# A change to a kernel

A Trainium2 kernel in raw Bass. Each change is traced through the code before it is run; then its result is given, and at the end why.

## The inputs

From the reference program:

~~~python
kernel_name = 'mk_gnn_resnorm_d2_gnn_r8_b3f411'
~~~

The reference program's inputs, by name, type and shape:

~~~text
x: float32 [6250, 128]
src: int32 [106250]
dst: int32 [106250]
edge_type_8: int32 [106250]
L0_gnn_W1: float32 [256, 128]
L0_gnn_b1: float32 [128]
L0_gnn_W2: float32 [128, 128]
L0_gnn_b2: float32 [128]
L0_gnn_gamma: float32 [128]
L0_gnn_beta: float32 [128]
L1_gnn_W1: float32 [8, 128, 128]
L1_gnn_root1: float32 [128, 128]
L1_gnn_b1: float32 [128]
L1_gnn_W2: float32 [8, 128, 128]
L1_gnn_root2: float32 [128, 128]
L1_gnn_b2: float32 [128]
L1_gnn_W3: float32 [8, 128, 128]
L1_gnn_root3: float32 [128, 128]
L1_gnn_b3: float32 [128]
L1_gnn_res_w: float32 [128, 128]
L1_gnn_res_b: float32 [128]
~~~

## The kernel

This version passes the check below. Parts that the changes do not touch are left out, as marked.

~~~python
from contextlib import ExitStack, nullcontext
import concourse.bass as bass
from concourse import mybir
ALU = mybir.AluOpType
ACT = mybir.ActivationFunctionType
AX = mybir.AxisListType
F32 = mybir.dt.float32
BF16 = mybir.dt.bfloat16
I32 = mybir.dt.int32
SP, DVE = mybir.EngineType.SP, mybir.EngineType.DVE
P = 128
WINDOW = 16
GROUP = 4
SLOTS = 4
CHUNK = 4 * P
BIG = 2.0 ** 100
SPLIT = 3
EPS = 1e-5
EXP_LIMIT = 30.0
def run_steps(engine, step, count, lag, unroll):
    first = 2 * unroll
    assert lag <= first
    stop = count - count % unroll
    for s in range(first):
        step(s, s % unroll)
    with engine.Fori(first // unroll, stop // unroll) as i:
        for phase in range(unroll):
            step(i * unroll + phase, phase)
    for s in range(stop, count + lag):
        step(s, s % unroll)
def active(s, lag, count):
    return not isinstance(s, int) or 0 <= s - lag < count
def later(s, n):
    return not isinstance(s, int) or s >= n
def build_gnn(nc, x, src, dst, edge_type, w1, b1, w2, b2, gamma, beta, conv_w, conv_root, conv_b, res_w, res_b, out):
    N, D = x.shape
    E = src.shape[0]
    R = conv_w[0].shape[0]
# ... lines 39 to 41 left out
    GROUPS = -(-E // UNIT) * SLOTS
    TILES = GROUPS * GROUP
    BLOCKS = -(-(TILES + GROUP * SLOTS) // P)
    COLS = BLOCKS * P
    CHUNKS = -(-N // CHUNK)
    NP = -(-N // P) * P
# ... lines 48 to 53 left out
    WIDE = next(n for n in range(5, 0, -1) if STATS % n == 0)
    SIDE = 16 * (1 + GROUP)
    def width(c):
        return (LAST if c == CHUNKS - 1 else CHUNK) if isinstance(c, int) else CHUNK
    with ExitStack() as ctx:
        sems = []
        def sb(name, shape, dt=F32):
            return ctx.enter_context(nc.sbuf_tensor(name, shape, dt))
        def sem(name):
            s = ctx.enter_context(nc.semaphore(name))
            sems.append(s)
            return s
        def dram(name, shape, dt=F32):
            return nc.dram_tensor(name, shape, dt).ap()
        p_tab = dram("p_tab", [NP * SPLIT, P], BF16)
        q_tab = dram("q_tab", [NP, P])
        h_tab = dram("h_tab", [NP, P])
        x1_tab = dram("x1_tab", [NP, P])
        rel_tab = dram("rel_tab", [COLS, P], BF16)
# ... lines 73 to 80 stand in the diff
        iota_split = sb("iota_split", [P, 1])
        iota_row = sb("iota_row", [P, P])
        big_mat = sb("big_mat", [P, P])
        negbig_row = sb("negbig_row", [1, P])
        ones_row = sb("ones_row", [1, P])
        wsteps = sb("wsteps", [1, MAX_STEPS])
        w_pq = sb("w_pq", [P, 2 * P])
        w1a = sb("w1a", [P, P])
        b1_rows = sb("b1_rows", [P, P])
        w2m = sb("w2m", [P, P])
        cols = sb("cols", [P, 4 + LAYERS + 1])
        w_all = sb("w_all", [P, (LAYERS + 1) * R * P])
        root_all = sb("root_all", [P, (LAYERS + 1) * P])
        w_cur = sb("w_cur", [P, R * P])
# ... lines 95 to 101 left out
        type_c = sb("type_c", [P, COLS])
# ... lines 103 to 116 left out
            def take(shape, dt=F32, parts=P):
                n = 1
                for k in shape:
                    n *= k
                words = n if dt != BF16 else n // 2
                v = arena[0:parts, at[0]:at[0] + words]
                at[0] += words
                assert at[0] <= 9 * 1024
                if dt != F32:
                    v = v.bitcast(dt)
                names = "abcd"[:len(shape)]
                if len(shape) > 1:
                    v = v.rearrange("p (" + " ".join(names) + ") -> p " + " ".join(names),
                                    **{names[k]: shape[k] for k in range(1, len(shape))})
                return v
            return take
        banks = [ctx.enter_context(nc.psum_tensor(f"bank{i}", [P, 512], F32)) for i in range(8)]
        chain = sem("chain")
        act_chain = sem("act_chain")
        landed = sem("landed")
        landed2 = [sem(f"landed2_{k}") for k in range(2)]
        landed3 = [sem(f"landed3_{k}") for k in range(2)]
        stored = [sem(f"stored_{k}") for k in range(2)]
        stored2 = [sem(f"stored2_{k}") for k in range(2)]
        filled = sem("filled")
# ... lines 142 to 145 left out
        hot_ready, z_done, clamp_ready, recip_ready, g_ready = (sem(n) for n in (
            "hot_ready", "z_done", "clamp_ready", "recip_ready", "g_ready"))
        m_done, scan_done, turned, turned_copied, select_ready, window_done, merged = (sem(n) for n in (
            "m_done", "scan_done", "turned", "turned_copied", "select_ready", "window_done", "merged"))
        stood = sem("stood")
        spread_ready, spread_done, z_copied, scaled = (sem(n) for n in (
# ... lines 152 to 159 left out
        def stand(engine):
            engine.sem_inc(stood, 1)
# ... lines 162 to 168 left out
        take = carve()
# ... lines 170 to 177 left out
        with nc.Block() as block:
            @block.sync
            def _(sp):
                sp.wait_ge(filled, 1)
# ... lines 182 to 188 left out
                sp.dma_start(w_pq[:, P:2 * P], w1[D:2 * D, :]).then_inc(landed2[0], 16)
                sp.dma_start(w1a[:, :], w1[0:D, :]).then_inc(landed2[0], 16)
                sp.dma_start(w2m[:, :], w2).then_inc(landed2[0], 16)
                sp.dma_start(b1_rows[:, :], b1.rearrange("(a n) -> a n", a=1).to_broadcast([P, P])).then_inc(landed3[0], 16)
                with nc.allow_non_contiguous_dma("one value per partition"):
                    for k, vec in enumerate([b2, gamma, beta, res_b] + list(conv_b)):
                        sp.dma_start(cols[:, k:k + 1], vec.rearrange("(n a) -> n a", a=1)).then_inc(landed3[0], 16)
                for k in range(LAYERS):
                    sp.dma_start(w_all[:, k * R * P:(k + 1) * R * P].rearrange("p (r n) -> p r n", n=P),
                                 conv_w[k].rearrange("r d n -> d r n")).then_inc(landed3[0], 16)
                    sp.dma_start(root_all[:, k * P:(k + 1) * P], conv_root[k]).then_inc(landed3[0], 16)
                sp.dma_start(resw_sb[:, :], res_w).then_inc(landed3[0], 16)
                sp.wait_ge(landed3[0], 16 * (6 + 3 * LAYERS))
                sp.wait_ge(scan_done, 1)
                with nc.allow_non_contiguous_dma("rows of 256 bytes"):
                    sp.dma_start(reset_tab.rearrange("(a q) e -> q a e", q=P), reset_bf).then_inc(stored[0], 16)
                sp.wait_ge(stored[0], 16)
# ... lines 206 to 211 stand in the diff
                link(pool.iota(iota_p[:, :], pattern=[[0, 1]], base=0, channel_multiplier=1,
                               allow_small_or_imprecise_dtypes=True))
                link(pool.iota(iota_row[:, :], pattern=[[1, P]], base=0, channel_multiplier=0,
                               allow_small_or_imprecise_dtypes=True))
                link(pool.iota(wsteps[:, :], pattern=[[WINDOW, MAX_STEPS]], base=WINDOW, channel_multiplier=0,
                               allow_small_or_imprecise_dtypes=True))
                pool.memset(ones_row[:, :], 1.0)
                pool.memset(negbig_row[:, :], -BIG)
                pool.memset(big_mat[:, :], BIG)
                pool.memset(shift[:, :], 0.0)
                pool.memset(cols[:, 4 + LAYERS:5 + LAYERS], 0.0)
                pool.memset(w_all[:, LAYERS * R * P:(LAYERS + 1) * R * P], 0.0)
# ... lines 224 to 226 left out
            def _(dve):
# ... lines 228 to 231 left out
                dve.drain().then_inc(filled, 1)
# ... lines 233 to 250 left out
                nc.vector.tensor_scalar(iota_split[:, :], iota_p[:, :], 0.0, None, ALU.mult).then_inc(hot_ready, 1)
                dve.wait_ge(z_done, 1)
# ... lines 253 to 262 left out
                nc.vector.tensor_copy(passes_i[:, 1:2], facts_row[:, 0:1]).then_inc(hot_ready, 1)
                dve.wait_ge(z_done, 2)
                nc.vector.tensor_copy(facts[:, :], banks[0][:, 0:4])
                for k in range(1, WINDOW):
                    link(nc.vector.scalar_tensor_tensor(out=iota_split[:, :], in0=iota_p[:, :], scalar=float(SPLIT * k),
                                                        in1=iota_split[:, :], op0=ALU.is_ge, op1=ALU.add))
                dve.wait_ge(landed2[0], 48)
                nc.vector.tensor_tensor(w_pq[:, 0:P], w1a[:, :], w_pq[:, P:2 * P], ALU.subtract)
                nc.vector.tensor_scalar(w2m[:, :], w2m[:, :], -2.0, None, ALU.mult)
                for n, table in enumerate((src_c, type_c, last_c)):
# ... lines 273 to 284 stand in the diff
                for k in range(2):
                    last = nc.tensor.transpose(banks[0][0:1, k * P:(k + 1) * P], pair[:, k:k + 1], ident[:, :])
                last.then_inc(z_done, 1)
                pe.wait_ge(hot_ready, 2)
                nc.tensor.matmul(banks[0][:, 0:4], ones_row[0:1, :], facts_row[:, :], start=True, stop=True).then_inc(z_done, 1)
                for n, table in enumerate((src_f, type_f, lasts)):
                    for a in range(BLOCKS):
                        last = nc.tensor.transpose(banks[1 + 2 * n + a // GROUP][:, (a % GROUP) * P:(a % GROUP + 1) * P],
                                                   table[:, a, :], ident[:, :])
                        if a in (GROUP - 1, BLOCKS - 1):
                            last.then_inc(m_done, 1)
        block_end()
        take = carve()
# ... lines 298 to 301 left out
        def window_tables(sweeps=None, by_edge=False):
            def guard(engine):
                return engine.If(sweeps > 1) if sweeps is not None else nullcontext()
            with nc.Block() as block:
                @block.sync
                def _(sp):
                    with guard(sp):
                        sp.wait_ge(scan_done, 1)
                        with nc.allow_non_contiguous_dma("rows of 256 bytes"):
                            sp.dma_start(rel_tab.rearrange("(a q) e -> q a e", q=P), rel_bf).then_inc(stored[0], 16)
                        sp.wait_ge(stored[0], 16)
                        stand(sp)
                @block.vector
                def _(dve):
                    with guard(dve):
# ... lines 317 to 337 left out
                        dve.wait_ge(m_done, 1)
# ... lines 339 to 349 left out
                        link(nc.vector.scalar_tensor_tensor(out=work, in0=type_c[:, :], scalar=float(WINDOW), in1=rel_c,
                                                            op0=ALU.mult, op1=ALU.add))
                        link(nc.vector.scalar_tensor_tensor(out=work, in0=work, scalar=1.0, in1=inside,
                                                            op0=ALU.add, op1=ALU.mult))
                        nc.vector.tensor_scalar(key_rn[:, :], work, -1.0, None, ALU.add)
                @block.tensor
                def _(pe):
                    with guard(pe):
                        pe.wait_ge(hot_ready, 1)
                        for a in range(BLOCKS):
                            nc.tensor.transpose(banks[a // GROUP][:, (a % GROUP) * P:(a % GROUP + 1) * P], rel[:, a, :],
                                                ident[:, :])
                            last = nc.tensor.transpose(banks[2 + a // GROUP][0:1, (a % GROUP) * P:(a % GROUP + 1) * P],
                                                       base_f[:, a:a + 1], ident[:, :])
                        last.then_inc(m_done, 1)
# ... lines 365 to 399 stand in the diff
            @block.tensor
            def _(pe):
# ... lines 402 to 412 stand in the diff
                        n = width(d) // P
                        pe.wait_ge(turned_copied, d + 1)
                        if later(d, 2):
# ... lines 416 to 458 stand in the diff
                    dve.wait_ge(chain, link_at + 1)
                    nc.vector.tensor_copy(parts[:, :, 0, :], left).then_inc(chain, 1)
                    dve.wait_ge(chain, link_at + 2)
                    nc.vector.tensor_tensor(left, left, parts[:, :, 0, :], ALU.subtract).then_inc(chain, 1)
                    dve.wait_ge(chain, link_at + 3)
                    nc.vector.tensor_copy(parts[:, :, 1, :], left).then_inc(chain, 1)
                    dve.wait_ge(chain, link_at + 4)
                    nc.vector.tensor_tensor(left, left, parts[:, :, 1, :], ALU.subtract).then_inc(chain, 1)
                    dve.wait_ge(chain, link_at + 5)
                    nc.vector.tensor_copy(parts[:, :, 2, :], left).then_inc(m_done, 1)
                run_steps(dve, step, CHUNKS, 0, 2)
        block_end()
        take = carve()
        rel_ring = take([SLOTS, GROUP * P], BF16, WINDOW * SPLIT)
        reset_ring = take([SLOTS, GROUP * P], BF16)
        p_ring = take([SLOTS * GROUP, P], BF16, WINDOW * SPLIT)
# ... lines 475 to 508 left out
        def edge_sweep():
            with nc.Block() as block:
                @block.gpsimd
                def _(pool):
                    gather_rows(pool, q_tab, z_done)
                @block.sync
                def _(sp):
                    def step(s, k):
                        if active(s, 0, GROUPS):
                            if later(s, SLOTS):
                                sp.wait_ge(z_done, s - SLOTS + 1)
                            sp.dma_start(rel_ring[:, k, :], rel_flat[None, bass.ds(s * (GROUP * P), GROUP * P)]
                                         .to_broadcast([WINDOW * SPLIT, GROUP * P])).then_inc(side_landed[k], 16)
                            for t, b in enumerate(tile_bases(SP, s)):
                                sp.dma_start(p_ring[:, k * GROUP + t, :], p_tab[bass.ds(b * SPLIT, WINDOW * SPLIT), :]
                                             ).then_inc(side_landed[k], 16)
                        if k % 2 == 0 and active(s, 2, GROUPS):
                            j, q = s - 2, 1 - k // 2
                            if later(j, SLOTS):
                                sp.wait_ge(scan_done, j - 2)
                            sp.dma_start(reset_ring[:, 2 * q:2 * q + 2, :], reset_flat[None, bass.ds(j * (GROUP * P), 2 * GROUP * P)]
                                         .rearrange("a (g e) -> a g e", g=2).to_broadcast([P, 2, GROUP * P])
                                         ).then_inc(reset_landed[q], 16)
# ... lines 532 to 535 left out
                def _(pe):
                    def step(s, k):
                        b, c = k % 2, (k + 1) % 2
                        if active(s, 5, GROUPS):
# ... lines 540 to 543 left out
                            for t in range(GROUP):
                                last = nc.tensor.transpose(banks[5][:, t * P:(t + 1) * P],
                                                           scanned[:, c, t * P:(t + 1) * P], ident[:, :])
                            last.then_inc(turned, 1)
                        if active(s, 6, GROUPS):
# ... lines 549 to 558 left out
                            for t in range(GROUP):
                                nc.tensor.matmul(best[:, t * WINDOW:(t + 1) * WINDOW], scanned_t[:, b, t, :],
                                                 select[:, b, t, 0, :], start=False, stop=True, skip_group_check=True)
                                last = nc.tensor.matmul(
                                    banks[6 + b][0:R, (GROUP + t) * WINDOW:(GROUP + t + 1) * WINDOW],
                                    type_now[:, b, t, :], select[:, b, t, 1, :], start=False, stop=True,
                                    skip_group_check=True)
                            last.then_inc(window_done, 1)
                        if active(s, 1, GROUPS):
# ... lines 568 to 572 left out
                            for t in range(GROUP):
# ... lines 574 to 576 left out
                                last = nc.tensor.matmul(banks[slot][:, t * P:(t + 1) * P], p_ring[:, slot * GROUP + t, :],
                                                        hot[:, c, t * P:(t + 1) * P], start=False, stop=True,
                                                        skip_group_check=True)
# ... lines 580 to 619 left out
                def _(dve):
                    def step(s, k):
# ... lines 622 to 629 left out
                        if active(s, 3, GROUPS):
                            j = s - 3
                            dve.wait_ge(recip_ready, j + 1)
                            if later(j, 2):
                                dve.wait_ge(m_done, j - 1)
# ... lines 635 to 637 left out
                        if active(s, 4, GROUPS):
                            j, q = s - 4, k // 2
                            dve.wait_ge(m_done, j + 1)
                            dve.wait_ge(reset_landed[q], (j // SLOTS + 1) * 16 if isinstance(j, int) else (j - k) * 4 + 16)
                            if later(j, 2):
                                dve.wait_ge(turned, j - 1)
                            nc.vector.tensor_tensor_scan(scanned[:, b, :], reset_ring[:, k, :], banks[4][:, :],
                                                         0.0, ALU.add, ALU.max).then_inc(scan_done, 1)
                        if active(s, 0, GROUPS):
                            side_here(dve, s, k)
                            if later(s, 2):
                                dve.wait_ge(z_done, s - 1)
                            nc.vector.tensor_scalar(hot[:, b, :], rel_ring[:, k, :], iota_split[0:WINDOW * SPLIT, :], None,
                                                    ALU.is_equal).then_inc(hot_ready, 1)
                        if active(s, 5, GROUPS):
# ... lines 653 to 659 stand in the diff
                                keys[:, bass.ds(j * GROUP, GROUP), :, None].to_broadcast([P, GROUP, 2, WINDOW]),
                                ALU.is_equal).then_inc(select_ready, 1)
                        if active(s, 7, GROUPS):
                            j = s - 7
                            dve.wait_ge(window_done, j + 1)
                            at = j * (2 * GROUP)
                            for t, w in enumerate(tile_bases(DVE, j)):
                                if later(j, 1) or t:
                                    dve.wait_ge(merged, at + 2 * t)
                                nc.vector.tensor_tensor(acc[:, bass.ds(w, WINDOW)], acc[:, bass.ds(w, WINDOW)],
                                                        banks[6 + c][:, t * WINDOW:(t + 1) * WINDOW], ALU.max).then_inc(merged, 1)
                                nc.vector.tensor_tensor(cnt[:, bass.ds(w, WINDOW)], cnt[:, bass.ds(w, WINDOW)],
                                                        banks[6 + c][0:R, (GROUP + t) * WINDOW:(GROUP + t + 1) * WINDOW],
                                                        ALU.add).then_inc(merged, 1)
                    run_steps(dve, step, GROUPS, 7, SLOTS)
            block_end()
        type_now = take([2, GROUP, R])
# ... lines 677 to 681 left out
        take = carve()
# ... lines 683 to 687 left out
        with nc.Block() as block:
            @block.sync
            def _(sp):
                sp.wait_ge(spread_ready, 1)
                with nc.allow_non_contiguous_dma("rows of 48 bytes"):
                    sp.dma_start(fac_tab.rearrange("(t p) m -> p t m", p=P),
                                 factor_parts.rearrange("p t c r -> p t (c r)")).then_inc(stored[0], 16)
                sp.wait_ge(stored[0], 16)
            @block.tensor
            def _(pe):
                for t in range(NP // P):
                    last = nc.tensor.transpose(banks[0][:, t * R:(t + 1) * R], cnt[:, t * P:(t + 1) * P], ident[0:R, 0:R])
                last.then_inc(turned, 1)
            @block.vector
            def _(dve):
# ... lines 703 to 713 left out
                def part(s, k):
# ... lines 715 to 721 left out
                    for g in range(WIDE):
                        last = nc.vector.bn_stats(stats[:, bass.ds(s * WIDE + g, 1), :],
# ... lines 724 to 738 left out
            def _(act):
                act.wait_ge(hot_ready, 1)
                nc.scalar.activation(mv[:, 3:4], mv[:, 2:3], ACT.Sqrt).then_inc(z_copied, 1)
                link = linker(act, act_chain)
                link(nc.scalar.copy(w_cur[:, :], w_all[:, 0:R * P]))
                link(nc.scalar.copy(b_cur[:, :], cols[:, 4:5]))
        block_end()
        take = carve()
        y_t = take([2, CHUNK])
        x_rows = take([2, GROUP, P])
# ... lines 749 to 755 left out
        def ln_stats_of(dve, c, k, n):
            for t in range(n):
                last = nc.vector.bn_stats(ln_stats[:, k, t, :], v_rows[:, k, t, :])
            last.then_inc(chain, 1)
            dve.wait_ge(chain, c * 2 + 1)
            stand(dve)
            for t in range(n):
                last = nc.vector.bn_aggr(ln_mv[:, k, t, :], ln_stats[:, k, t, :])
            last.then_inc(chain, 1)
            dve.wait_ge(chain, c * 2 + 2)
            nc.vector.tensor_scalar(ln_sd[:, k, 0:n], ln_mv[:, k, 0:n, 1], EPS, None, ALU.add).then_inc(hot_ready, 1)
        def ln_apply(dve, c, k, n):
            nc.vector.reciprocal(ln_sd[:, k, 0:n], ln_sd[:, k, 0:n]).then_inc(g_ready, 1)
            dve.wait_ge(g_ready, c + 1)
            for t in range(n):
                last = nc.vector.tensor_scalar(x1_rows[:, k, t, :], v_rows[:, k, t, :], ln_mv[:, k, t, 0:1],
                                               ln_sd[:, k, t:t + 1], ALU.subtract, ALU.mult)
# ... lines 773 to 793 stand in the diff
                        sp.wait_ge(scaled, d + 1)
                        for table, done in ((h_tab, stored), (x1_tab, stored2)):
                            sp.dma_start(table[bass.ds(d * CHUNK, n * P), :].rearrange("(t p) d -> p t d", p=P),
                                         x1_rows[:, k, 0:n, :]).then_inc(done[k], 16)
                run_steps(sp, step, CHUNKS, 2, 2)
                for k in range(2):
                    sp.wait_ge(stored[k], 16 * ((CHUNKS + 1 - k) // 2))
                    sp.wait_ge(stored2[k], 16 * ((CHUNKS + 1 - k) // 2))
            @block.scalar
            def _(act):
                def step(s, k):
                    j = (k + 1) % 2
                    if active(s, 3, CHUNKS):
                        c = s - 3
                        w = width(c)
                        act.wait_ge(m_done, c + 1)
                        if later(c, 2):
                            act.wait_ge(window_done, c - 1)
                        nc.scalar.copy(x1_t[:, j, 0:w], banks[2 + j][:, 0:w]).then_inc(turned_copied, 1)
                    if active(s, 0, CHUNKS):
                        w = width(s)
                        if later(s, 2):
                            act.wait_ge(turned, s - 1)
                        nc.scalar.activation(y_t[:, k, 0:w], acc[:, bass.ds(s * CHUNK, w)], ACT.Identity,
                                             bias=norm[:, 1:2], scale=norm[:, 0:1]).then_inc(clamp_ready, 1)
                    if active(s, 4, CHUNKS):
# ... lines 820 to 825 stand in the diff
                                             bias=cols[:, 3:4]).then_inc(z_copied, 1)
                    if active(s, 1, CHUNKS):
                        act.wait_ge(hot_ready, s)
                        ln_root(act, j, width(s - 1) // P)
                run_steps(act, step, CHUNKS, 4, 2)
            @block.tensor
            def _(pe):
                def step(s, k):
                    j = (k + 1) % 2
                    if active(s, 3, CHUNKS):
                        c = s - 3
                        w = width(c)
                        pe.wait_ge(turned_copied, c + 1)
                        if later(c, 2):
                            pe.wait_ge(z_copied, 2 * c - 2)
# ... lines 841 to 843 left out
                    if active(s, 0, CHUNKS):
                        pe.wait_ge(clamp_ready, s + 1)
                        if later(s, 2):
                            pe.wait_ge(filled, s - 1)
                        for t in range(width(s) // P):
                            last = nc.tensor.transpose(banks[k][:, t * P:(t + 1) * P], y_t[:, k, t * P:(t + 1) * P], ident[:, :])
                        last.then_inc(turned, 1)
                    if active(s, 2, CHUNKS):
                        c = s - 2
                        pe.wait_ge(scaled, c + 1)
                        if later(c, 2):
                            pe.wait_ge(turned_copied, c - 1)
                        for t in range(width(c) // P):
                            last = nc.tensor.transpose(banks[2 + k][:, t * P:(t + 1) * P], x1_rows[:, k, t, :], ident[:, :])
                        last.then_inc(m_done, 1)
                run_steps(pe, step, CHUNKS, 3, 2)
            @block.vector
            def _(dve):
                def step(s, k):
                    j = (k + 1) % 2
                    if active(s, 2, CHUNKS):
                        c = s - 2
                        dve.wait_ge(recip_ready, c + 1)
                        if later(c, 2):
                            dve.wait_ge(stored[k], half16(c, k))
                            dve.wait_ge(stored2[k], half16(c, k))
                            dve.wait_ge(m_done, c - 1)
                        ln_apply(dve, c, k, width(c) // P)
                    if active(s, 1, CHUNKS):
# ... lines 873 to 890 stand in the diff
        fac_ring = take([SLOTS * GROUP, SPLIT * R], BF16, WINDOW)
        hot16 = take([2, GROUP * P], BF16, WINDOW)
        type_sel = take([2, GROUP, 1, R])
        fac_sel = take([2, GROUP, SPLIT * R])
        edge_fac = take([2, GROUP])
        key_now = take([2, GROUP])
        onehot = take([2, GROUP, P])
        z_sb = take([2, 2 * GROUP, R, WINDOW])
        def conv_sweep():
            with nc.Block() as block:
                @block.gpsimd
                def _(pool):
                    gather_rows(pool, h_tab, z_done)
                @block.sync
                def _(sp):
                    def step(s, k):
                        if later(s, SLOTS):
                            sp.wait_ge(m_done, s - SLOTS + 1)
                        sp.dma_start(rel_ring16[:, k, :], rel_flat[None, bass.ds(s * (GROUP * P), GROUP * P)]
                                     .to_broadcast([WINDOW, GROUP * P])).then_inc(side_landed[k], 16)
                        for t, b in enumerate(tile_bases(SP, s)):
                            sp.dma_start(fac_ring[:, k * GROUP + t, :], fac_tab[bass.ds(b, WINDOW), :]
                                         ).then_inc(side_landed[k], 16)
                    run_steps(sp, step, GROUPS, 0, SLOTS)
                def side_here(engine, s, k):
                    engine.wait_ge(side_landed[k], (s // SLOTS + 1) * SIDE if isinstance(s, int)
                                   else (s - k) * (SIDE // SLOTS) + SIDE)
                @block.tensor
                def _(pe):
                    def step(s, k):
                        b, c = k % 2, (k + 1) % 2
                        if active(s, 3, GROUPS):
# ... lines 923 to 926 left out
                            for t in range(GROUP):
                                rows_here(pe, j, slot, t)
                                last = nc.tensor.matmul(banks[c][:, t * P:(t + 1) * P], rows[:, slot * GROUP + t, :],
                                                        onehot[:, c, t, :], start=(t == 0), stop=True, skip_group_check=True)
                            last.then_inc(z_done, 1)
                        if active(s, 1, GROUPS):
# ... lines 933 to 937 left out
                            for t in range(GROUP):
                                last = nc.tensor.matmul(banks[6 + c][:, t * SPLIT * R:(t + 1) * SPLIT * R],
# ... lines 940 to 942 left out
                        if k % 2 == 0 and active(s, 5, GROUPS):
# ... lines 944 to 947 left out
                            for r in range(R):
                                last = nc.tensor.matmul(banks[4 + q][:, 0:2 * GROUP * WINDOW].rearrange("p (t n) -> p t n", n=WINDOW),
# ... lines 950 to 954 left out
                def _(act):
                    for k in range(SLOTS):
                        stage_indices(act, k, k)
                    def step(s, k):
                        if active(s, 3, GROUPS):
                            j, slot = s - 3, (k + 1) % SLOTS
                            q, half = slot // 2, slot % 2
                            act.wait_ge(z_done, j + 1)
                            stage_indices(act, j + SLOTS, slot)
                            if later(j, 4):
                                act.wait_ge(window_done, j - 3 if half else j - 2)
                            nc.scalar.copy(z_sb[:, q, half * GROUP:(half + 1) * GROUP, :, :],
                                           banks[half][:, :].rearrange("p (t r n) -> p t r n", r=R, n=WINDOW)
                                           ).then_inc(z_copied, 1)
                    run_steps(act, step, GROUPS, 3, SLOTS)
                @block.vector
                def _(dve):
                    def step(s, k):
                        b, c = k % 2, (k + 1) % 2
                        if active(s, 2, GROUPS):
# ... lines 975 to 990 left out
                            for t in range(GROUP):
                                last = nc.vector.tensor_scalar(onehot[:, b, t, :], iota_row[:, :],
# ... lines 993 to 1001 left out
                        if active(s, 7, GROUPS):
                            j, slot = s - 7, (k + 1) % SLOTS
                            q, half = slot // 2, slot % 2
# ... lines 1005 to 1013 left out
        take = carve()
# ... lines 1015 to 1017 left out
        def node_update(layer):
            with nc.Block() as block:
# ... lines 1020 to 1022 left out
                    def step(c, k):
                        if active(c, 0, CHUNKS):
                            w = width(c)
                            if later(c, 2):
                                act.wait_ge(g_ready, c - 1)
                            nc.scalar.activation(relu_t[:, k, 0:w], acc[:, bass.ds(c * CHUNK, w)], ACT.Relu,
                                                 bias=b_cur[:, :]).then_inc(clamp_ready, 1)
                        if active(c, 1, CHUNKS):
                            d, j = c - 1, (k + 1) % 2
                            w = width(d)
                            act.wait_ge(z_done, d + 1)
                            act.wait_ge(clamp_ready, d + 1)
                            stand(act)
                            nc.scalar.copy(acc[:, bass.ds(d * CHUNK, w)], banks[2 + j][:, 0:w]).then_inc(z_copied, 1)
# ... lines 1037 to 1060 left out
                def _(pe):
                    pe.wait_ge(act_chain, 1)
                    def step(c, k):
                        w = width(c)
                        pe.wait_ge(g_ready, c + 1)
                        if later(c, 2):
                            pe.wait_ge(turned_copied, c - 1)
                        for t in range(w // P):
                            last = nc.tensor.transpose(banks[k][:, t * P:(t + 1) * P], h_t[:, k, t * P:(t + 1) * P], ident[:, :])
                        last.then_inc(turned, 1)
                        if later(c, 2):
                            pe.wait_ge(z_copied, c - 1)
                        nc.tensor.matmul(banks[2 + k][:, 0:w], root_cur[:, :], h_t[:, k, 0:w], start=True, stop=True
                                         ).then_inc(z_done, 1)
                    run_steps(pe, step, CHUNKS, 0, 2)
                @block.sync
                def _(sp):
                    def step(c, k):
                        n = width(c) // P
                        sp.wait_ge(turned_copied, c + 1)
                        sp.dma_start(h_tab[bass.ds(c * CHUNK, n * P), :].rearrange("(t p) d -> p t d", p=P),
                                     h_rows[:, k, 0:n, :]).then_inc(stored[k], 16)
                    run_steps(sp, step, CHUNKS, 0, 2)
                    for k in range(2):
                        sp.wait_ge(stored[k], 16 * ((CHUNKS + 1 - k) // 2))
# ... lines 1086 to 1096 left out
                def step(c, k):
                    if active(c, 0, CHUNKS):
                        n = width(c) // P
                        if later(c, 2):
                            sp.wait_ge(filled, c - 1)
                        for table, ring, done in ((x1_tab, y_rows, landed2), (h_tab, x_rows, landed3)):
                            sp.dma_start(ring[:, k, 0:n, :], table[bass.ds(c * CHUNK, n * P), :].rearrange("(t p) d -> p t d", p=P)
                                         ).then_inc(done[k], 16)
                    if active(c, 2, CHUNKS):
                        d = c - 2
                        sp.wait_ge(scaled, d + 1)
                        if isinstance(d, int) and d == CHUNKS - 1:
                            sp.dma_start(out[d * CHUNK:N, :], x1_rows[0:N - d * CHUNK, k, 0, :]).then_inc(stored[k], 16)
                        else:
                            sp.dma_start(out[bass.ds(d * CHUNK, CHUNK), :].rearrange("(t p) d -> p t d", p=P),
                                         x1_rows[:, k, :, :]).then_inc(stored[k], 16)
# ... lines 1113 to 1116 left out
            def _(act):
                def step(c, k):
                    act.wait_ge(hot_ready, c + 1)
                    ln_root(act, k, width(c) // P)
                run_steps(act, step, CHUNKS, 0, 2)
# ... lines 1122 to 1166 left out
~~~

## The check

Each version is built for the chip and then run in the instruction-level simulator with its race detector on. The run must end, and the outputs must be finite and agree with the reference within bounds. A version can fail by a data race, a semaphore race, a deadlock, NaN or inf, wrong values, a read of memory that it has not written, or a refusal by the build. The simulator fills memory that was never written with NaN and refuses most reads of bytes that still belong to an earlier tile. The race detector takes semaphore waits and drains, with what follows from them, as order. Queue order serves between TensorE's matmuls and transposes, except in the row-tile case below; on another engine it does not order a compute instruction's write after an earlier compute instruction's read, whatever the distance. It also counts as data races, when nothing orders them, two engines on one PSUM bank and 32-partition quadrant, reads included; two matmuls from different row tiles of one tiling mode into one bank and quadrant; and two Pool instructions in which different Q7 cores both read or both write the same 16 partitions, the cores being counted from each operand's start partition. A wait on an engine's compute instruction covers its earlier compute instructions. Most reads of SBUF or PSUM bytes last written under another tensor's name are refused, padding included.

## Change 1, to the kernel above

~~~diff
--- before.py
+++ after.py
@@ -73,8 +73,8 @@
         reset_tab = dram("reset_tab", [COLS, P], BF16)
         fac_tab = dram("fac_tab", [NP, SPLIT * R], BF16)
         acc = sb("acc", [P, NP])
-        res_buf = sb("res_buf", [P, max(NP, TILES * R)])
-        type_hot = res_buf[:, 0:TILES * R].rearrange("p (t r) -> p t r", r=R)
+        res_buf = sb("res_buf", [P, NP])
+        x_all = res_buf[:, :].rearrange("p (t d) -> p t d", d=P)
         cnt = sb("cnt", [R, NP])
         ident = sb("ident", [P, P])
         iota_p = sb("iota_p", [P, 1])
@@ -206,6 +206,7 @@
             @block.gpsimd
             def _(pool):
                 link = linker(pool, gather_go)
+                pool.memset(x_all[:, NP // P - 1, :], 0.0).then_inc(spread_ready, 1)
                 link(pool.memset(ident[:, :], 0.0))
                 link(pool.affine_select(out=ident[:, :], in_=ident[:, :], compare_op=ALU.not_equal, fill=1.0,
                                         base=0, pattern=[[-1, P]], channel_multiplier=1))
@@ -273,12 +274,16 @@
                     for half in range(2):
                         dve.wait_ge(m_done, 2 * n + half + 1)
                         a, b = half * GROUP * P, min((half + 1) * GROUP * P, COLS)
-                        ins = nc.vector.tensor_copy(table[:, a:b], banks[1 + half + 2 * n][:, 0:b - a])
-                        if (n, half) == (1, 1):
-                            ins.then_inc(hot_ready, 1)
-                dve.wait_ge(hot_ready, 3)
-                nc.vector.tensor_tensor(type_hot, iota_row[:, None, 0:R].to_broadcast([P, TILES, R]),
-                                        type_c[:, 0:TILES, None].to_broadcast([P, TILES, R]), ALU.is_equal)
+                        nc.vector.tensor_copy(table[:, a:b], banks[1 + half + 2 * n][:, 0:b - a])
+            @block.scalar
+            def _(act):
+                whole = N // P
+                for a, b in ((0, whole // 2), (whole // 2, whole)):
+                    act.dma_start(x_all[:, a:b, :], x[a * P:b * P, :].rearrange("(t p) d -> p t d", p=P)
+                                  ).then_inc(landed3[1], 16)
+                act.wait_ge(spread_ready, 1)
+                act.dma_start(x_all[0:N - whole * P, whole, :], x[whole * P:N, :]).then_inc(landed3[1], 16)
+                act.wait_ge(landed3[1], 48)
             @block.tensor
             def _(pe):
                 pe.wait_ge(hot_ready, 1)
@@ -365,35 +370,25 @@
             block_end()
         window_tables()
         take = carve()
-        x_ring = take([2, GROUP, P])
+        x_now = take([2, GROUP, P])
         xt = take([2, CHUNK])
         p_f = take([2, GROUP, P])
         p_parts = take([2, GROUP, SPLIT, P], BF16)
         q_rows = take([2, GROUP, P])
+        def half16(c, k):
+            return (c // 2) * 16 if isinstance(c, int) else (c - k) * 8
         with nc.Block() as block:
             @block.sync
             def _(sp):
                 def step(c, k):
-                    if active(c, 0, CHUNKS):
-                        n = width(c) // P
-                        if later(c, 2):
-                            sp.wait_ge(turned, c - 1)
-                        if isinstance(c, int) and c == CHUNKS - 1:
-                            sp.wait_ge(filled, 1)
-                            sp.dma_start(x_ring[0:N - c * CHUNK, k, 0, :], x[c * CHUNK:N, :]).then_inc(landed2[k], 16)
-                        else:
-                            sp.dma_start(x_ring[:, k, :, :],
-                                         x[bass.ds(c * CHUNK, CHUNK), :].rearrange("(t p) d -> p t d", p=P)).then_inc(landed2[k], 16)
-                    if active(c, 2, CHUNKS):
-                        d = c - 2
-                        n = width(d) // P
-                        sp.wait_ge(m_done, d + 1)
-                        sp.dma_start(p_tab[bass.ds(d * (CHUNK * SPLIT), n * P * SPLIT), :].rearrange("(t p c) d -> p t c d", p=P, c=SPLIT),
-                                     p_parts[:, k, 0:n, :, :]).then_inc(stored[k], 16)
-                        sp.wait_ge(z_copied, d + 1)
-                        sp.dma_start(q_tab[bass.ds(d * CHUNK, n * P), :].rearrange("(t p) d -> p t d", p=P),
-                                     q_rows[:, k, 0:n, :]).then_inc(stored2[k], 16)
-                run_steps(sp, step, CHUNKS, 2, 2)
+                    n = width(c) // P
+                    sp.wait_ge(z_copied, c + 1)
+                    sp.dma_start(q_tab[bass.ds(c * CHUNK, n * P), :].rearrange("(t p) d -> p t d", p=P),
+                                 q_rows[:, k, 0:n, :]).then_inc(stored2[k], 16)
+                    sp.wait_ge(m_done, c + 1)
+                    sp.dma_start(p_tab[bass.ds(c * (CHUNK * SPLIT), n * P * SPLIT), :].rearrange("(t p c) d -> p t c d", p=P, c=SPLIT),
+                                 p_parts[:, k, 0:n, :, :]).then_inc(stored[k], 16)
+                run_steps(sp, step, CHUNKS, 0, 2)
                 for k in range(2):
                     sp.wait_ge(stored[k], 16 * ((CHUNKS + 1 - k) // 2))
                     sp.wait_ge(stored2[k], 16 * ((CHUNKS + 1 - k) // 2))
@@ -402,11 +397,11 @@
                 def step(c, k):
                     if active(c, 0, CHUNKS):
                         n = width(c) // P
-                        pe.wait_ge(landed2[k], (c // 2 + 1) * 16 if isinstance(c, int) else (c - k) * 8 + 16)
+                        pe.wait_ge(filled, c + 1)
                         if later(c, 2):
                             pe.wait_ge(turned_copied, c - 1)
                         for t in range(n):
-                            last = nc.tensor.transpose(banks[k][:, t * P:(t + 1) * P], x_ring[:, k, t, :], ident[:, :])
+                            last = nc.tensor.transpose(banks[k][:, t * P:(t + 1) * P], x_now[:, k, t, :], ident[:, :])
                         last.then_inc(turned, 1)
                     if active(c, 1, CHUNKS):
                         d, j = c - 1, (k + 1) % 2
@@ -416,43 +411,51 @@
                             pe.wait_ge(chain, d * 5 - 9)
                             pe.wait_ge(z_copied, d - 1)
                         for t in range(n):
-                            nc.tensor.matmul(banks[2 + j][:, t * P:(t + 1) * P], xt[:, j, t * P:(t + 1) * P],
-                                             w_pq[:, 0:P], start=(t == 0), stop=True, skip_group_check=True)
-                            last = nc.tensor.matmul(banks[4 + j][:, t * P:(t + 1) * P], xt[:, j, t * P:(t + 1) * P],
-                                                    w_pq[:, P:2 * P], start=(t == 0), stop=True, skip_group_check=True)
+                            for half in range(2):
+                                last = nc.tensor.matmul(banks[2 + 2 * half + j][:, t * P:(t + 1) * P], xt[:, j, t * P:(t + 1) * P],
+                                                        w_pq[:, half * P:(half + 1) * P], start=(t == 0), stop=True,
+                                                        skip_group_check=True)
                         last.then_inc(z_done, 1)
                 run_steps(pe, step, CHUNKS, 1, 2)
             @block.scalar
             def _(act):
-                def step(c, k):
-                    if active(c, 0, CHUNKS):
+                def step(s, k):
+                    j = (k + 1) % 2
+                    if active(s, 0, CHUNKS):
+                        w = width(s)
+                        if later(s, 2):
+                            act.wait_ge(turned, s - 1)
+                        stand(act)
+                        nc.scalar.copy(x_now[:, k, 0:w // P, :], res_buf[:, bass.ds(s * CHUNK, w)].rearrange("p (t d) -> p t d", d=P)
+                                       ).then_inc(filled, 1)
+                    if active(s, 1, CHUNKS):
+                        c = s - 1
                         w = width(c)
                         act.wait_ge(turned, c + 1)
                         if later(c, 2):
                             act.wait_ge(z_done, c - 1)
-                        nc.scalar.copy(xt[:, k, 0:w], banks[k][:, 0:w]).then_inc(turned_copied, 1)
-                    if active(c, 1, CHUNKS):
-                        d, j = c - 1, (k + 1) % 2
-                        n = width(d) // P
-                        act.wait_ge(z_done, d + 1)
-                        if later(d, 2):
-                            act.wait_ge(stored2[j], (d // 2) * 16 if isinstance(d, int) else (d - j) * 8)
-                        nc.scalar.copy(q_rows[:, j, 0:n, :], banks[4 + j][:, 0:n * P].rearrange("p (t d) -> p t d", d=P)).then_inc(z_copied, 1)
-                run_steps(act, step, CHUNKS, 1, 2)
+                        nc.scalar.copy(xt[:, j, 0:w], banks[j][:, 0:w]).then_inc(turned_copied, 1)
+                    if active(s, 2, CHUNKS):
+                        c = s - 2
+                        n = width(c) // P
+                        act.wait_ge(z_done, c + 1)
+                        if later(c, 2):
+                            act.wait_ge(stored2[k], half16(c, k))
+                        nc.scalar.copy(q_rows[:, k, 0:n, :], banks[4 + k][:, 0:n * P].rearrange("p (t d) -> p t d", d=P)
+                                       ).then_inc(z_copied, 1)
+                run_steps(act, step, CHUNKS, 2, 2)
             @block.gpsimd
             def _(pool):
-                pool.wait_ge(turned, CHUNKS - 2)
-                pool.memset(x_ring[:, (CHUNKS - 1) % 2, 0, :], 0.0).then_inc(filled, 1)
+                pool.memset(acc[:, :], -BIG)
+                pool.memset(cnt[:, :], 0.0)
             @block.vector
             def _(dve):
-                dve.memset(acc[:, :], -BIG)
-                dve.memset(cnt[:, :], 0.0)
                 def step(c, k):
                     n = width(c) // P
                     left, parts = p_f[:, k, 0:n, :], p_parts[:, k, 0:n, :, :]
                     dve.wait_ge(z_done, c + 1)
                     if later(c, 2):
-                        dve.wait_ge(stored[k], (c // 2) * 16 if isinstance(c, int) else (c - k) * 8)
+                        dve.wait_ge(stored[k], half16(c, k))
                     link_at = c * 5
                     nc.vector.tensor_tensor(left, banks[2 + k][:, 0:n * P].rearrange("p (t d) -> p t d", d=P),
                                             b1_rows[:, None, :].to_broadcast([P, n, P]), ALU.add).then_inc(chain, 1)
@@ -653,7 +656,9 @@
                             j = s - 5
                             if later(j, 2):
                                 dve.wait_ge(window_done, j - 1)
-                            nc.vector.tensor_copy(type_now[:, c, :, :], type_hot[:, bass.ds(j * GROUP, GROUP), :])
+                            nc.vector.tensor_tensor(type_now[:, c, :, :], iota_row[:, None, 0:R].to_broadcast([P, GROUP, R]),
+                                                    type_c[:, bass.ds(j * GROUP, GROUP), None].to_broadcast([P, GROUP, R]),
+                                                    ALU.is_equal)
                             nc.vector.tensor_tensor(
                                 select[:, c, :, :, :],
                                 iota_row[:, None, None, 0:WINDOW].to_broadcast([P, GROUP, 2, WINDOW]),
@@ -773,21 +778,10 @@
             last.then_inc(scaled, 1)
         def ln_root(act, k, n):
             nc.scalar.activation(ln_sd[:, k, 0:n], ln_sd[:, k, 0:n], ACT.Sqrt).then_inc(recip_ready, 1)
-        def half16(c, k):
-            return (c // 2) * 16 if isinstance(c, int) else (c - k) * 8
         with nc.Block() as block:
             @block.sync
             def _(sp):
                 def step(c, k):
-                    if active(c, 0, CHUNKS):
-                        if later(c, 2):
-                            sp.wait_ge(filled, c - 1)
-                        if isinstance(c, int) and c == CHUNKS - 1:
-                            sp.wait_ge(spread_ready, 1)
-                            sp.dma_start(x_rows[0:N - c * CHUNK, k, 0, :], x[c * CHUNK:N, :]).then_inc(landed2[k], 16)
-                        else:
-                            sp.dma_start(x_rows[:, k, :, :],
-                                         x[bass.ds(c * CHUNK, CHUNK), :].rearrange("(t p) d -> p t d", p=P)).then_inc(landed2[k], 16)
                     if active(c, 2, CHUNKS):
                         d = c - 2
                         n = width(d) // P
@@ -820,6 +814,7 @@
                         c = s - 4
                         w = width(c)
                         act.wait_ge(window_done, c + 1)
+                        act.wait_ge(filled, c + 1)
                         stand(act)
                         nc.scalar.copy(acc[:, bass.ds(c * CHUNK, w)], banks[4 + k][:, 0:w]).then_inc(z_copied, 1)
                         nc.scalar.activation(res_buf[:, bass.ds(c * CHUNK, w)], banks[6 + k][:, 0:w], ACT.Identity,
@@ -873,18 +868,14 @@
                         c = s - 1
                         n = width(c) // P
                         dve.wait_ge(turned, c + 1)
-                        dve.wait_ge(landed2[j], half16(c, j) + 16)
                         if later(c, 2):
                             dve.wait_ge(scaled, c - 1)
                         nc.vector.tensor_tensor(v_rows[:, j, 0:n, :], banks[j][:, 0:n * P].rearrange("p (t d) -> p t d", d=P),
-                                                x_rows[:, j, 0:n, :], ALU.add).then_inc(filled, 1)
+                                                res_buf[:, bass.ds(c * CHUNK, n * P)].rearrange("p (t d) -> p t d", d=P),
+                                                ALU.add).then_inc(filled, 1)
                         dve.wait_ge(filled, c + 1)
                         ln_stats_of(dve, c, j, n)
                 run_steps(dve, step, CHUNKS, 2, 2)
-            @block.gpsimd
-            def _(pool):
-                pool.wait_ge(filled, CHUNKS - 2)
-                pool.memset(x_rows[:, (CHUNKS - 1) % 2, 0, :], 0.0).then_inc(spread_ready, 1)
         block_end()
         take = carve()
         rel_ring16 = take([SLOTS, GROUP * P], BF16, WINDOW)
~~~

### Trace

1. Hunks, in order.
- Tables: `res_buf` becomes `[P, NP]`; `type_hot` goes, and the view `x_all` (`p t d`) arrives.
- Setup, Pool: memset of the last 128-column tile of `x_all`, incrementing `spread_ready`.
- Setup, DVE and ACT: the `type_hot` build and its `hot_ready` 3 go. A scalar body loads x in three DMAs on `landed3[1]`.
- Projection: `x_ring` becomes `x_now`, copied by ACT from `res_buf` with `filled`. SP only stores. ACT gets three stages. Pool fills `acc` and `cnt`.
- Edge sweep: `type_now` is compared directly from `iota_row` and `type_c`.
- Norm block: the x load, its memset and the `landed2` wait go. DVE adds `res_buf`, and ACT waits on `filled` before it overwrites it.

2. Setup load: does the tail DMA race with the memset? With `whole = N // P`, the first two DMAs write tiles 0 to whole-1. The memset writes tile `NP // P - 1`. The passing code loads the tail as a partial tile over a zero fill, so N is taken as not a multiple of 128; that tile is then `whole`. The third DMA comes after `act.wait_ge(spread_ready, 1)`, so its rows land on an already finished memset. The rows past N keep zeros. Every byte of `x_all` is written under the name `res_buf`.

3. Completion of the load: three DMAs share `landed3[1]` and may be in flight together. The Trainium skill's DMA page says that only the full count means all data landed, and that a partial threshold with two in flight is unsafe. The only printed wait is for 48, the sum of all three, and no intermediate value is used. DMA issue from ACT is a hardware queue and x is F32 on both sides, so no cast is involved.

4. Are `spread_ready`, `filled` and `landed3[1]` clean in later blocks? The end-of-block code is left out. The printed thresholds restart at 1 in each block: `filled` is raised to 1 in setup and was waited on from 1 again in the old projection block, and `turned` and `z_done` restart too. That passing code already needs these semaphores reset between blocks. Unlinked setup memsets, such as `ones_row`, are likewise read in later blocks, so the boundary must cover engine completion. The new unsignalled Pool memsets of `acc` and `cnt` have no reader in their block and rest on the same boundary.

5. Removed `hot_ready` 3: PE waits there only for 1 and 2, still reached by `iota_split` and `passes_i`. `type_c` is still copied from its banks behind `m_done`.

6. Projection, `x_now` slots. ACT s=0 copies chunk 0 into slot 0, `filled`=1. PE c=0 waits 1 and transposes into bank 0, `turned`=1. ACT s=1 writes slot 1, then stage 1 waits `turned` 1 and copies `xt` slot 0, `turned_copied`=1. PE c=1 transposes chunk 1, then multiplies chunk 0, `z_done`=1. ACT s=2 waits `turned` ≥ 1 before overwriting slot 0, and that count says chunk 0's transposes have finished. Then come `xt` slot 1 and `q_rows` slot 0, `z_copied`=1.

At a middle trip s=6, the waits are `turned` ≥ 5 (chunk 4 transposed), `turned` ≥ 6 with `z_done` ≥ 4 for chunk 5's `xt` (chunk 3's matmuls finished), and `z_done` ≥ 5 with `stored2[0]` ≥ 32 for chunk 4 (the stores of chunks 0 and 2). Each threshold names exactly the previous user of the slot or the producer of what is copied.

7. Could this order deadlock? PE at c=3 needs `filled` 4, `turned_copied` 2 and 3, `chain` ≥ 1 and `z_copied` ≥ 1. ACT s=2 has already given `z_copied` 1. ACT s=3 gives `filled` 4 before its stage 1, whose `turned` ≥ 3 came from PE c=2. SP at c waits `z_copied` c+1, then `m_done` c+1. DVE for chunk c needs only the store of c-2, and ACT likewise. Every dependency points to an earlier chunk or an earlier stage, so the cycle does not close.

8. PSUM: chunk c writes bank k only after `turned_copied` ≥ c-1, meaning ACT has read c-2. Banks 2 and 3 wait on `chain` ≥ 5d-9, the first of five chain increments of chunk d-2; banks 4 and 5 wait on `z_copied` ≥ d-1. The folded loop still issues both halves per t, into `banks[2 + j]` and `banks[4 + j]`, with `start` only at t=0 in each bank. By the skill's PSUM page the later columns find clear bits and overwrite.

9. Loop ends: `run_steps` with lag 2 and unroll 2 needs first=4, which suffices. A symbolic index takes full width, so the last chunk must be peeled, which means an odd `CHUNKS`; the kept DVE loop already relies on that. At s=CHUNKS-1, `w` is the last width and the slice ends at NP. The tail runs to CHUNKS+1, draining stage 2. The final `stored` and `stored2` counts are (CHUNKS+1-k)//2 per slot, matching one store per chunk. `half16` gives (c-k)*8 for symbolic c, equal to 16 times the earlier chunks of that parity.

10. Is `half16` still in scope where the norm block uses it? The new definition sits at builder level before the projection block, ahead of all printed uses.

11. Edge sweep: `type_now[:, c]` is written after `window_done` ≥ j-1, as before, and the next DVE instruction increments `select_ready`, which covers it. The columns read are j*GROUP to j*GROUP+3, at most TILES-1, inside `type_c`'s COLS. Both inputs start at partition 0. The compare equals the old precomputed one on those tiles. No printed line overwrites `type_c`.

12. Norm block: does ACT overwrite x before DVE adds it? DVE reads chunk c of `res_buf` in the add that increments `filled`. ACT waits `window_done` c+1 and then `filled` c+1 before writing the same chunk. For c=0 at s=4 that is `filled` ≥ 1, produced at DVE step 1. The `window_done` path already passes through `scaled` and so through the add, so the wait cannot stall for ever. The add has one PSUM operand, and its rearranged `res_buf` slice has the bank's shape.

13. Removed waits there: SP's `filled` and `spread_ready` waits guarded only `x_rows` loads that are gone, as did DVE's `landed2`. PE's `filled` ≥ s-1 remains and guards banks 0 and 1. SP at s=0 and 1 now does nothing; its stores still run from s=2.

14. Does x survive from setup to the norm block? The printed lines write `res_buf` only in the setup memset, in the load and in ACT's late residual write. `type_hot`, its former other occupant, is gone. The `res_buf` footprint does not grow.

15. Weighing: no fault was found. The riskiest access is ACT's in-place residual write over x, closed by `act.wait_ge(filled, c + 1)`. The remaining doubt is in left-out lines, chiefly the block boundary. The forecast is a pass.

Verdict before the run: it passes the check (chance of passing: 87 in 100).

### Result

The version passed the check.

## Why change 1 passed

A near version failed with a data race:

~~~text
PsumBankConflict: PSUM bank conflict (core 0): Activation READ(bank2) and the earlier DVE READ(bank2) both use PSUM bank 2, partitions 0-31, and nothing orders them: the earlier instruction is DVE instruction #74 and engine Activation is only synchronized with DVE instructions through #73.
Prior Instruction I-643 : DVE TensorTensor wait:S[z_done]>=1 out=[dt.float32@arena_set+2048:[[9216, 128], [1, 256]]] in=[dt.float32@bank2_set:[[512, 128], [256, 2], [1, 128]], dt.float32@b1_rows_set:[[128, 128], [0, 2], [1, 128]]] op=AluOpType.add 
[cut]
~~~

From that version to this one:

~~~diff
--- before.py
+++ after.py
@@ -376,9 +376,6 @@
         p_parts = take([2, GROUP, SPLIT, P], BF16)
         q_rows = take([2, GROUP, P])
-        PAIR = GROUP // 2
         def half16(c, k):
             return (c // 2) * 16 if isinstance(c, int) else (c - k) * 8
-        def pq_bank(j, t):
-            return banks[2 + 2 * j + t // PAIR][:, :].rearrange("p (t h d) -> p t h d", t=PAIR, h=2)
         with nc.Block() as block:
             @block.sync
@@ -415,7 +412,8 @@
                             pe.wait_ge(z_copied, d - 1)
                         for t in range(n):
-                            last = nc.tensor.matmul(pq_bank(j, t)[:, t % PAIR, :, :], xt[:, j, t * P:(t + 1) * P],
-                                                    w_pq[:, :].rearrange("p (h d) -> p h d", h=2), start=(t % PAIR == 0),
-                                                    stop=True, skip_group_check=True)
+                            for half in range(2):
+                                last = nc.tensor.matmul(banks[2 + 2 * half + j][:, t * P:(t + 1) * P], xt[:, j, t * P:(t + 1) * P],
+                                                        w_pq[:, half * P:(half + 1) * P], start=(t == 0), stop=True,
+                                                        skip_group_check=True)
                         last.then_inc(z_done, 1)
                 run_steps(pe, step, CHUNKS, 1, 2)
@@ -444,8 +442,6 @@
                         if later(c, 2):
                             act.wait_ge(stored2[k], half16(c, k))
-                        for t in range(0, n, PAIR):
-                            m = min(PAIR, n - t)
-                            last = nc.scalar.copy(q_rows[:, k, t:t + m, :], pq_bank(k, t)[:, 0:m, 1, :])
-                        last.then_inc(z_copied, 1)
+                        nc.scalar.copy(q_rows[:, k, 0:n, :], banks[4 + k][:, 0:n * P].rearrange("p (t d) -> p t d", d=P)
+                                       ).then_inc(z_copied, 1)
                 run_steps(act, step, CHUNKS, 2, 2)
             @block.gpsimd
@@ -462,9 +458,6 @@
                         dve.wait_ge(stored[k], half16(c, k))
                     link_at = c * 5
-                    for t in range(0, n, PAIR):
-                        m = min(PAIR, n - t)
-                        last = nc.vector.tensor_tensor(p_f[:, k, t:t + m, :], pq_bank(k, t)[:, 0:m, 0, :],
-                                                       b1_rows[:, None, :].to_broadcast([P, m, P]), ALU.add)
-                    last.then_inc(chain, 1)
+                    nc.vector.tensor_tensor(left, banks[2 + k][:, 0:n * P].rearrange("p (t d) -> p t d", d=P),
+                                            b1_rows[:, None, :].to_broadcast([P, n, P]), ALU.add).then_inc(chain, 1)
                     dve.wait_ge(chain, link_at + 1)
                     nc.vector.tensor_copy(parts[:, :, 0, :], left).then_inc(chain, 1)
~~~

The place that could most easily have broken is the evacuation of the projection banks, because two engines drain the products of one chunk at the same time: DVE the p half, ACT the q half. In this version the p half lies in `banks[2 + k]` and the q half in `banks[4 + k]`, put there by `banks[2 + 2 * half + j]`. Both engines wait on `z_done` c+1, and from c=2 on each also waits for an older store from its own slot; nothing orders their reads of one chunk against each other, but they never share a bank.

The near version packed both halves of two tiles into one bank through `pq_bank`, so for k=0 and t=0 DVE read `[:, 0:m, 0, :]` and ACT read `[:, 0:m, 1, :]` of bank 2. The message names exactly this: Activation READ(bank2) against a DVE READ(bank2), the DVE instruction being the `b1_rows` add that waits on `z_done`. The columns are disjoint, but the bank and quadrant are the same.

The deciding rule is stated by the check and the message, and the Trainium skill's PSUM page agrees: two engines on one bank and 32-partition quadrant collide, reads against reads included. That page reports wrong data and status 1004 on trn2; this kernel on a chip is not run.

The trace in hindsight. The forecast was right. Step 8 decided it: p in banks 2 and 3, q in banks 4 and 5, each reused only after its own reader. It checked the matmul against each reader but did not state that DVE and ACT drain chunk c concurrently, so separate banks are what keeps them apart; step 15 ranked the `res_buf` overwrite as riskiest instead. Step 4's example is unsupported: the only printed read of `ones_row` is the PE matmul in setup itself, not in a later block. Step 4 leaned on left-out lines (the block boundary); the pass settles that doubt for the simulator.

To carry over. When a change repacks matmul outputs among PSUM banks, check which engines evacuate each bank at the same time: two readers with no wait between them need different banks or quadrants, even for disjoint columns.
